# A change to a kernel

A Trainium2 kernel in Tile. Each change is traced through the code before it is run; then its result is given, and at the end why.

## The inputs

From the reference program:

~~~python
kernel_name = 'mk_gnn_preln_d1_gnn_r16_673c24'
~~~

The reference program's inputs, by name, type and shape:

~~~text
x: float32 [1024, 512]
src: int32 [16384]
dst: int32 [16384]
L0_gnn_cond: float32 [16, 256, 512]
L0_gnn_bn_w: float32 [512]
L0_gnn_bn_b: float32 [512]
L0_gnn_gcn_in_w: float32 [512, 512]
L0_gnn_gcn_in_b: float32 [512]
L0_gnn_gcn_out_w: float32 [512, 512]
L0_gnn_gcn_out_b: float32 [512]
L0_gnn_Wq: float32 [4, 512, 512]
L0_gnn_Wk: float32 [4, 512, 512]
L0_gnn_Wv: float32 [4, 512, 512]
L0_gnn_Wo: float32 [4, 512, 512]
L0_gnn_ln2_w: float32 [4, 512]
L0_gnn_ln2_b: float32 [4, 512]
L0_gnn_ln3_w: float32 [4, 512]
L0_gnn_ln3_b: float32 [4, 512]
L0_gnn_geglu_w: float32 [4, 512, 4096]
L0_gnn_geglu_b: float32 [4, 4096]
L0_gnn_ffo_w: float32 [4, 2048, 512]
L0_gnn_ffo_b: float32 [4, 512]
~~~

## The kernel

This version passes the check below.

~~~python
from contextlib import ExitStack
import concourse.bass as bass
import concourse.tile as tile
from concourse import mybir
from concourse.masks import make_identity
from concourse._compat import with_exitstack
F32 = mybir.dt.float32
F16 = mybir.dt.float16
BF16 = mybir.dt.bfloat16
F32R = mybir.dt.float32r
I32 = mybir.dt.int32
AF = mybir.ActivationFunctionType
OP = mybir.AluOpType
AX = mybir.AxisListType
P = 128
EPS = 1e-5
RSQRT_SEED = float(0x5F3759DF)
@with_exitstack
def gnn_kernel(
    ctx: ExitStack,
    tc: tile.TileContext,
    x: bass.AP,
    src: bass.AP,
    dst: bass.AP,
    cond: bass.AP,
    bn_w: bass.AP,
    bn_b: bass.AP,
    gcn_in_w: bass.AP,
    gcn_in_b: bass.AP,
    gcn_out_w: bass.AP,
    gcn_out_b: bass.AP,
    Wq: bass.AP,
    Wk: bass.AP,
    Wv: bass.AP,
    Wo: bass.AP,
    ln2_w: bass.AP,
    ln2_b: bass.AP,
    ln3_w: bass.AP,
    ln3_b: bass.AP,
    geglu_w: bass.AP,
    geglu_b: bass.AP,
    ffo_w: bass.AP,
    ffo_b: bass.AP,
    out: bass.AP,
):
    nc = tc.nc
    N, D = x.shape
    E = src.shape[0]
    BS, M, DC = cond.shape
    L = Wq.shape[0]
    DFF = ffo_w.shape[1]
    H = 8
    DH = D // H
    NB = N // P
    KC = D // P
    HP = H // 2
    ET = E // P
    NPG = N // BS
    NG = NB
    R = DFF // D
    MB = M // P
    assert (D, DC, DH, NPG) == (512, 512, 64, 64) and M == 256
    const = ctx.enter_context(tc.tile_pool(name="const", bufs=1))
    slots = ctx.enter_context(tc.tile_pool(name="slots", bufs=36))
    work = ctx.enter_context(tc.tile_pool(name="work", bufs=10))
    hpool = ctx.enter_context(tc.tile_pool(name="hpool", bufs=1))
    rows = ctx.enter_context(tc.tile_pool(name="rows", bufs=2))
    small = ctx.enter_context(tc.tile_pool(name="small", bufs=4))
    dram = ctx.enter_context(tc.tile_pool(name="dram", bufs=1, space=bass.MemoryType.DRAM))
    psum = ctx.enter_context(tc.tile_pool(name="psum", bufs=8, space=bass.MemoryType.PSUM))
    def bank(name):
        return psum.tile([P, 512], F32, tag="bank", name=name)
    def t512(name, dtype=F32):
        return work.tile([P, 512], dtype, tag="t512", name=name)
    def slot(name):
        return slots.tile([P, 2, 512], F32, tag="slot", name=name)
    def slots_of(n, name):
        return [slot(f"{name}_{i}") for i in range(n)]
    def load_w(w2d, name):
        w = slots_of(2, name)
        for i in range(2):
            load_w.last = nc.sync.dma_start(
                w[i], w2d[2 * i * P:2 * (i + 1) * P, :].rearrange("(k p) f -> p k f", p=P)
            )
        return w
    def load_row(vec, offset, name):
        t = rows.tile([P, D], F32, tag="row", name=name)
        nc.sync.dma_start(
            t, bass.AP(tensor=vec.tensor, offset=vec.offset + offset, ap=[[0, P], [1, D]])
        )
        return t
    def four(t):
        return t.rearrange("p (a b) -> p a b", a=4)
    def rsqrt(var, name, eps=0.0):
        k = var.shape[1]
        def t(n, dtype=F32):
            return small.tile([P, k], dtype, tag=f"rs_{n}{k}", name=f"{n}_{name}",
                              bufs=4 if k == 1 else 2)
        v = t("v")
        nc.vector.tensor_scalar(v, var, float(eps), None, OP.add)
        y = t("y")
        nc.vector.tensor_scalar(y.bitcast(I32), v.bitcast(I32), -0.5, RSQRT_SEED, OP.mult, OP.add)
        for i in range(3):
            a = t("a")
            nc.vector.scalar_tensor_tensor(a, y, -0.5, v, OP.mult, OP.mult)
            b = t("b")
            nc.vector.tensor_tensor(b, a, y, OP.mult)
            y2 = t("y")
            nc.vector.scalar_tensor_tensor(y2, b, 1.5, y, OP.add, OP.mult)
            y = y2
        return y
    def moments(xts, name, kept=None):
        n = len(xts)
        mv = kept
        if mv is None:
            mv = small.tile([P, 2 * n], F32, tag=f"mv{n}", name=f"mv_{name}", bufs=2)
        for i, xt in enumerate(xts):
            st = small.tile([P, 6], F32, tag="st", name=f"st_{name}_{i}")
            nc.vector.bn_stats(st, xt)
            nc.vector.bn_aggr(mv[:, 2 * i:2 * i + 2], st)
        return mv, rsqrt(mv.rearrange("p (n c) -> p n c", c=2)[:, :, 1], name, EPS)
    def scaled(xts, mv, rstd, name, to=None):
        xns = []
        for i, xt in enumerate(xts):
            xn = to[i] if to else t512(f"xn_{name}_{i}")
            nc.vector.tensor_scalar(xn, xt, mv[:, 2 * i:2 * i + 1], rstd[:, i:i + 1],
                                    OP.subtract, OP.mult)
            xns.append(xn)
        return xns
    def normalised(xts, name):
        return scaled(xts, *moments(xts, name), name)
    def transposed(t, name):
        pt = bank(f"tr_{name}")
        for k in range(4):
            transposed.last = nc.tensor.transpose(pt[:, k * P:(k + 1) * P],
                                                  t[:, k * P:(k + 1) * P], ident)
        return pt
    ident = const.tile([P, P], F32, name="ident")
    make_identity(nc, ident)
    ones = const.tile([P, 1], F32, name="ones")
    nc.vector.memset(ones, 1.0)
    cols = const.tile([P, 4 * L * KC + 2 * KC], F32, name="cols")
    gcols = const.tile([P, L * 2 * DFF // P], F32, name="gcols")
    dinv = const.tile([P, NB], F32, name="dinv")
    x_mean = const.tile([P, 2, NB], F32, name="x_mean")
    x_root = const.tile([P, NB], F32, name="x_root")
    c_dram = dram.tile([NB, P, N], F32, name="c_dram")
    left_dram = dram.tile([NB, P, N], F32, name="left_dram")
    LN2W, LN2B, LN3W, LN3B = (i * L * KC for i in range(4))
    BNW = 4 * L * KC
    BNB = BNW + KC
    hall = hpool.tile([P, NB, D], F32, name="hall")
    h = [hall[:, nb, :] for nb in range(NB)]
    cond_dram = dram.tile([NG, P, 7 * 512], F32, name="cond_dram")
    def sums_of_b(t, b11, b12, b21, b22, t1, t2, t4, t_last=None):
        t.tensor_tensor(t1, b12, b11, OP.subtract)
        t.tensor_tensor(b12, b22, b12, OP.subtract)
        t.tensor_tensor(t2, b22, t1, OP.subtract)
        (t_last or t).tensor_tensor(t4, b21, t2, OP.subtract)
    def sums_of_a(t, a11, a12, a21, a22, s1, s2, s4):
        t.tensor_tensor(s1, a21, a22, OP.add)
        t.tensor_tensor(a21, a11, a21, OP.subtract)
        t.tensor_tensor(s2, s1, a11, OP.subtract)
        t.tensor_tensor(s4, a12, s2, OP.subtract)
    def halves_of(t):
        return t.rearrange("p (a b) -> p a b", a=2)
    def cond_blocks(t):
        b = [halves_of(t[i][:, j, :]) for i in range(4) for j in range(2)]
        return [b[0], b[1], b[3], b[6], b[4], b[5], b[2]]
    def turn_cond(g, by=(0, 1)):
        t = slots_of(4, f"ct_0_{g}")
        tiles = raw_conds.pop(g)
        for i, ctile in enumerate(tiles):
            pt = transposed(ctile, f"cond_{g}_{i}")
            r0 = (i % MB) * P
            to = t[i // MB].rearrange("p a (b c) -> p a b c", b=2)[:, :, :, r0:r0 + P]
            of = pt.rearrange("p (a b c) -> p a b c", a=2, b=2)
            if by[i % 2]:
                nc.vector.tensor_copy(to, of)
            else:
                nc.scalar.copy(to, of)
        return t
    def sum_cond(g, t):
        b = [t[i][:, j, :] for i in range(4) for j in range(2)]
        sums_of_b(nc.gpsimd, b[0], b[2], b[1], b[3], b[4], b[5], b[6])
        unsaved.append((g, t))
    def prepare_cond(g):
        t = turn_cond(g)
        sum_cond(g, t)
        return cond_blocks(t)
    unsaved, raw_conds = [], {}
    def fetch_cond(g):
        if g < NG:
            raw_conds[g] = [t512(f"cond_{g}_{i}") for i in range(2 * MB)]
            for i, ctile in enumerate(raw_conds[g]):
                nc.sync.dma_start(
                    ctile, cond[2 * g + i // MB, (i % MB) * P:(i % MB + 1) * P, :]
                )
    def save_conds():
        while unsaved:
            g, t = unsaved.pop()
            for i in range(4):
                to = cond_dram[g][:, 1024 * i:min(1024 * (i + 1), 3584)]
                nc.sync.dma_start(to, t[i].rearrange("p a b -> p (a b)")[:, :to.shape[1]])
    def load_cond(l, g):
        t = slots_of(4, f"ct_{l}_{g}")
        for i in range(4):
            of = cond_dram[g][:, 1024 * i:min(1024 * (i + 1), 3584)]
            nc.sync.dma_start(t[i].rearrange("p a b -> p (a b)")[:, :of.shape[1]], of)
        return cond_blocks(t)
    def next_cond(l, g):
        if g < NG:
            conds[l, g] = load_cond(l, g) if l else prepare_cond(g)
    conds = {}
    def blocks_of_w(w):
        return [w[k][:, :, d * M:(d + 1) * M] for d in range(2) for k in range(2)]
    def multiply(to, left, right, cols_of, start):
        for n, (l0, l1, r0, r1) in enumerate(cols_of):
            at = to if len(cols_of) == 1 else to[:, n * (r1 - r0):(n + 1) * (r1 - r0)]
            for k in range(2):
                nc.tensor.matmul(at, left[:, k, l0:l1], right[:, k, r0:r1],
                                 start=start and n == 0 and k == 0,
                                 stop=n == len(cols_of) - 1 and k == 1, skip_group_check=True)
    def blocks_out(t):
        return [t[d][:, :, b * M:(b + 1) * M] for d in range(2) for b in range(2)]
    def of_k(w, right):
        return lambda i, to, start: multiply(
            to, w[i], right[i], [(c * P, (c + 1) * P, 0, M) for c in range(2)], start)
    def of_v(w, right):
        return lambda i, to, start: multiply(
            to, right[i], w[i], [(c * P, (c + 1) * P, 0, M) for c in range(2)], start)
    def begin(l, g, x, of, s1):
        t = slots_of(2, f"{x}_{l}_{g}")
        a = bank(f"pa_{x}_{l}_{g}")
        of(0, a, True)
        nc.scalar.copy(s1, a)
        yield t, s1
        of(1, a, False)
        nc.scalar.copy(blocks_out(t)[0], halves_of(a))
    graph = ExitStack()
    gp = graph.enter_context(tc.tile_pool(name="graph", bufs=1))
    edges_i = gp.tile([ET, 2, P], I32, name="edges_i")
    nc.sync.dma_start(edges_i[:, 0, :], src.rearrange("(t p) -> t p", p=P))
    nc.scalar.dma_start(edges_i[:, 1, :], dst.rearrange("(t p) -> t p", p=P))
    xs = slots_of(NB // 2, "x")
    xb = [xs[nb // 2][:, nb % 2, :] for nb in range(NB)]
    for nb in range(NB):
        (nc.scalar if nb % 2 else nc.sync).dma_start(xb[nb], x[nb * P:(nb + 1) * P, :])
    fetch_cond(0)
    raw_wk = load_w(Wk[0], "wk_0")
    w_in = load_w(gcn_in_w, "w_in")
    raw_wv = load_w(Wv[0], "wv_0")
    fetch_cond(1)
    ids_f = slot("ids_f").rearrange("p a b -> p (a b)")
    numbered = nc.gpsimd.iota(ids_f, pattern=[[1, N]], base=0, channel_multiplier=0,
                   allow_small_or_imprecise_dtypes=True)
    ids = gp.tile([P, N], F16, name="ids")
    tid = gp.tile([P, 1], I32, name="tid")
    nc.gpsimd.iota(tid, pattern=[[0, 1]], base=0, channel_multiplier=1)
    n_cols = cols.shape[1]
    prow = gp.tile([n_cols, P], F32, name="prow")
    at = 0
    for vec in (ln2_w, ln2_b, ln3_w, ln3_b):
        nc.gpsimd.dma_start(prow[at:at + L * KC, :], vec.rearrange("l (k p) -> (l k) p", p=P))
        at += L * KC
    for vec in (bn_w, bn_b):
        nc.gpsimd.dma_start(prow[at:at + KC, :], vec.rearrange("(k p) -> k p", p=P))
        at += KC
    grow = gp.tile([P, P], F32, name="grow")
    nc.gpsimd.dma_start(grow, geglu_b.rearrange("l (c p) -> (l c) p", p=P))
    WIN = 48
    AHEAD = (WIN - N // ET) // 2
    first_of = [min(max(t * (N // ET) - AHEAD, 0), N - WIN) for t in range(ET)]
    edges_f = gp.tile([ET, 3, P], F32, name="edges_f")
    nc.vector.tensor_copy(edges_f[:, 2, :], edges_i[:, 1, :])
    first = gp.tile([P, 2], F32, name="first")
    nc.vector.tensor_scalar(first[:, 0:1], tid, float(N // ET), float(-AHEAD), OP.mult, OP.add)
    nc.vector.tensor_scalar(first[:, 0:1], first[:, 0:1], 0.0, float(N - WIN), OP.max, OP.min)
    nc.vector.tensor_scalar(first[:, 1:2], first[:, 0:1], float(WIN), None, OP.add)
    part_i = gp.tile([ET, 2, P], I32, name="part_i")
    nc.vector.tensor_scalar(part_i[:, 0, :], edges_i[:, 0, :], P - 1, None, OP.bitwise_and)
    nc.vector.tensor_scalar(part_i[:, 1, :], edges_i[:, 0, :], 7, None, OP.logical_shift_right)
    high = gp.tile([ET, P], F32, name="high")
    nc.vector.tensor_copy(high, part_i[:, 1, :])
    nc.vector.tensor_copy(edges_f[:, 0, :], part_i[:, 0, :])
    nc.vector.scalar_tensor_tensor(edges_f[:, 1, :], high, float(WIN), edges_f[:, 2, :],
                                   OP.mult, OP.add)
    nc.vector.tensor_scalar(edges_f[:, 1, :], edges_f[:, 1, :], first[:, 0:1], None, OP.subtract)
    ends = gp.tile([P, 2], F32, name="ends")
    nc.vector.tensor_reduce(ends[:, 0:1], edges_f[:, 2, :], AX.X, OP.min)
    nc.vector.tensor_reduce(ends[:, 1:2], edges_f[:, 2, :], AX.X, OP.max)
    outside = gp.tile([P, 2], F32, name="outside")
    nc.vector.tensor_tensor(outside[:, 0:1], ends[:, 0:1], first[:, 0:1], OP.is_lt)
    outside_last = nc.vector.tensor_tensor(outside[:, 1:2], ends[:, 1:2], first[:, 1:2], OP.is_ge)
    pe = bank("edges")
    for i in range(2):
        nc.tensor.transpose(pe[:, i * P:(i + 1) * P], edges_f[:, i, :], ident)
    pout = bank("outside")
    nc.tensor.matmul(pout[:1, :2], ones, outside, start=True, stop=True)
    pc = bank("pc")
    nc.tensor.transpose(pc[:, :n_cols], prow, ident[:n_cols, :n_cols])
    pg = bank("pg")
    nc.tensor.transpose(pg[:, :P], grow, ident)
    edges_t = gp.tile([P, 2, ET], F32, name="edges_t")
    nc.scalar.copy(edges_t, pe[:, :2 * P].rearrange("p (a b) -> p a b", a=2))
    low_t, key_t = edges_t[:, 0, :], edges_t[:, 1, :]
    minus_low = gp.tile([P, ET], F32, name="minus_low")
    nc.scalar.mul(minus_low, pe[:, :P], -1.0)
    n_out = gp.tile([1, 2], F32, name="n_out")
    nc.vector.tensor_copy(n_out, pout[:1, :2])
    total_out = gp.tile([1, 1], I32, name="total_out")
    nc.vector.tensor_tensor(total_out, n_out[:, 0:1], n_out[:, 1:2], OP.add)
    nc.scalar.copy(cols, pc[:, :n_cols])
    nc.scalar.copy(gcols, pg[:, :P])
    ids_made = nc.scalar.copy(ids, ids_f)
    (_, load_act, load_pe, load_dve, _), (unsorted,) = nc.values_load_multi_w_load_instructions(total_out, min_val=0,
                                                                   max_val=2 * P)
    with tc.issue_after(load_pe.ins), tc.issue_after(load_act.ins):
        turned = [turn_cond(0, (0, 0))]
    cond_turned = transposed.last
    h0T = [slots_of(2, f"h0T{i}") for i in range(2)]
    with tc.issue_after(outside_last.ins):
        mean, root = moments(xb, "x", x_mean.rearrange("p a b -> p (a b)"))
    with tc.issue_after(numbered.ins):
        nc.gpsimd.tensor_copy(x_root, root)
    for nb, xn in enumerate(scaled(xb, mean, root, "x", xb)):
        with tc.issue_after(cond_turned.ins):
            pt = transposed(xn, f"x{nb}")
        c0 = (nb % 4) * P
        for k in range(2):
            with tc.issue_after(ids_made.ins):
                nc.scalar.activation(h0T[nb // 4][k][:, :, c0:c0 + P],
                                     four(pt)[:, 2 * k:2 * k + 2, :], AF.Relu)
    bmv = small.tile([P, KC, 2], F32, tag="bmv", name="bmv", bufs=1)
    bst = small.tile([P, KC, 2, 6], F32, tag="bst", name="bst", bufs=1)
    for i in range(2):
        for k in range(KC):
            nc.vector.bn_stats(bst[:, k, i, :], h0T[i][k // 2][:, k % 2, :])
    for k in range(KC):
        nc.vector.bn_aggr(bmv[:, k, :], bst[:, k, :, :].rearrange("p a b -> p (a b)"))
    brs = rsqrt(bmv[:, :, 1], "bn", EPS)
    bscale, bmean, bshift = (small.tile([P, KC], F32, tag=f"{n}", name=f"{n}", bufs=1)
                             for n in ("bscale", "bmean", "bshift"))
    nc.vector.tensor_tensor(bscale, brs, cols[:, BNW:BNW + KC], OP.mult)
    nc.vector.tensor_tensor(bmean, bmv[:, :, 0], bscale, OP.mult)
    nc.vector.tensor_tensor(bshift, cols[:, BNB:BNB + KC], bmean, OP.subtract)
    for i in range(2):
        for k in range(KC):
            hk = h0T[i][k // 2][:, k % 2, :]
            if k % 2:
                scaled_last = nc.vector.tensor_scalar(hk, hk, bscale[:, k:k + 1],
                                                      bshift[:, k:k + 1], OP.mult, OP.add)
            else:
                shifted_last = nc.scalar.activation(hk, hk, AF.Identity, bias=bshift[:, k:k + 1],
                                                    scale=bscale[:, k:k + 1])
    def project_steps(nb, hT, w, name, emit):
        ph = bank(f"hw_{name}_{nb}")
        c0 = (nb % 4) * P
        for k in range(KC):
            nc.tensor.matmul(ph, hT[nb // 4][k // 2][:, k % 2, c0:c0 + P],
                             w[k // 2][:, k % 2, :], start=(k == 0), stop=(k == KC - 1),
                             skip_group_check=True)
            yield
        emit(nb, ph)
    def project_block(*args):
        for _ in project_steps(*args):
            pass
    def rows_of(name):
        pairs = slots_of(NB // 2, name)
        return [pairs[nb // 2][:, nb % 2, :] for nb in range(NB)]
    def by_sources(t):
        return t.rearrange("p a (s n) -> p (a s) n", n=P)
    C = slots_of(NB, "c")
    counts = [by_sources(c.bitcast(F32R)) for c in C]
    ident_16 = gp.tile([P, P], BF16, name="ident_16")
    nc.gpsimd.tensor_copy(ident_16, ident)
    sums = slot("sums")
    sums_t = sums.rearrange("p a b -> p (a b)")
    pdeg = bank("deg")
    HALF = P // 2
    def degrees(d, of, part):
        nc.vector.tensor_tensor(part, of[:, 0, :], of[:, 1, :], OP.add)
        nc.vector.tensor_tensor(part[:, :2 * P], part[:, :2 * P], part[:, 2 * P:], OP.add)
        of_d = sums_t[:, d * P:(d + 1) * P]
        nc.vector.tensor_tensor(of_d, part[:, :P], part[:, P:2 * P], OP.add)
        nc.tensor.matmul(pdeg[:, d:d + 1], of_d, ones, start=True, stop=True,
                         skip_group_check=True)
    def low_hot(t, name):
        hot = gp.tile([P, P], BF16, tag="low", name=name, bufs=5)
        nc.vector.tensor_scalar(hot, ids[:, :P], low_t[:, t:t + 1], None, OP.is_equal)
        return hot
    def low_hots(t, n):
        off = gp.tile([P, n, P], BF16, tag="off", name=f"off_{t}", bufs=2)
        for i in range(n):
            nc.scalar.activation(off[:, i, :], ids[:, :P], AF.Abs, bias=minus_low[:, t + i:t + i + 1])
        nc.scalar.activation(off, off, AF.Relu, bias=1.0, scale=-1.0)
        return [off[:, i, :] for i in range(n)]
    acc, counted, lows = {}, {}, {}
    def touched(t):
        f = first_of[t]
        return range(f // HALF, (f + WIN - 1) // HALF + 1)
    def count(t):
        if t % 8 == 0:
            lows.update(zip(range(t + 4, t + 8), low_hots(t + 4, 4)))
        low = lows.pop(t) if t in lows else low_hot(t, f"lo_{t}")
        hot = gp.tile([P, NB, WIN], BF16, tag="hot", name=f"hot_{t}", bufs=10)
        nc.vector.tensor_scalar(hot.rearrange("p s n -> p (s n)"), ids[:, :NB * WIN],
                                key_t[:, t:t + 1], None, OP.is_equal)
        for j in touched(t):
            begun = j in acc
            if not begun:
                acc[j] = bank(f"cs_{j}")
            done = t + 1 == ET or j not in touched(t + 1)
            n0, n1 = max(first_of[t], j * HALF), min(first_of[t] + WIN, (j + 1) * HALF)
            to = acc[j].rearrange("p (s n) -> p s n", n=HALF)
            if done:
                nc.tensor.matmul(to[:, j // 2, :], ident_16,
                                 ident_16[:, j % 2 * HALF:(j % 2 + 1) * HALF],
                                 start=False, stop=False, skip_group_check=True)
            nc.tensor.matmul(to[:, :, n0 - j * HALF:n1 - j * HALF],
                             low, hot[:, :, n0 - first_of[t]:n1 - first_of[t]],
                             start=not begun, stop=done, skip_group_check=True)
            if done:
                nc.scalar.copy(counts[j // 2][:, :, j % 2 * HALF:(j % 2 + 1) * HALF], to)
                counted[j] = t
        for j, when in list(counted.items()):
            if t - when >= 8:
                if j % 2:
                    degrees(j // 2, C[j // 2], t512(f"part_{j // 2}"))
                del counted[j]
    def count_any():
        pe = bank("edges_any")
        for i, of in enumerate((edges_f[:, 2, :], high)):
            nc.tensor.transpose(pe[:, i * P:(i + 1) * P], of, ident)
        both = hall[:, 0, :2 * ET].rearrange("p (a t) -> p a t", a=2)
        nc.vector.tensor_copy(both, pe[:, :2 * P].rearrange("p (a b) -> p a b", a=2))
        masks = by_sources(hall[:, 1:3, :])
        for s in range(NB):
            nc.vector.tensor_scalar(masks[:, s, :], both[:, 1, :], float(s), None, OP.is_equal)
        for quarter in range(4):
            of = [bank(f"ca_{quarter}_{s}") for s in range(4)]
            n0 = quarter * 2 * P
            for t in range(ET):
                low = low_hot(t, f"la_{quarter}_{t}")
                for s in range(NB):
                    hot = gp.tile([P, 2 * P], BF16, tag="hot", name=f"ha_{quarter}_{t}_{s}",
                                  bufs=10)
                    nc.vector.tensor_scalar(hot, ids[:, n0:n0 + 2 * P], both[:, 0, t:t + 1],
                                            masks[:, s, t:t + 1], OP.is_equal, OP.mult)
                    c0 = s % 2 * 2 * P
                    nc.tensor.matmul(of[s // 2][:, c0:c0 + 2 * P], low, hot,
                                     start=(t == 0 and s % 2 == 0),
                                     stop=(t == ET - 1 and s % 2 == 1), skip_group_check=True)
            for q in range(2):
                d = 2 * quarter + q
                c0 = (d % 2 * 2 + q) * P
                nc.tensor.matmul(of[d // 2][:, c0:c0 + P], ident_16, ident_16,
                                 start=False, stop=True, skip_group_check=True)
            whole = [hall[:, 3:5, :], hall[:, 5:7, :]]
            for s in range(4):
                for i in range(2):
                    for q in range(2):
                        nc.scalar.copy(by_sources(whole[q])[:, 2 * s + i, :],
                                       of[s][:, (2 * i + q) * P:(2 * i + q + 1) * P])
            for q in range(2):
                d = 2 * quarter + q
                degrees(d, whole[q], hall[:, 7, :])
                nc.scalar.copy(C[d].bitcast(F32R), whole[q])
                nc.vector.tensor_tensor(whole[q], whole[q], C[d], OP.subtract)
                nc.sync.dma_start(left_dram[d].rearrange("p (a b) -> p a b", a=2), whole[q])
        root = rsqrt(pdeg[:, :NB], "deg_any")
        begin_h()
        add_left(sums, [hs_in], h, root, "in")
    def begin_h():
        nc.sync.dma_start(hall, bass.AP(tensor=gcn_in_b.tensor, offset=gcn_in_b.offset,
                                        ap=[[0, P], [0, NB], [1, D]]))
    def add_left(left, parts, to, root, name):
        for d in range(NB):
            nc.sync.dma_start(left.rearrange("p a b -> p (a b)"), left_dram[d])
            pl = bank(f"left_{name}_{d}")
            for s in range(NB):
                of = by_sources(left)[:, s, :]
                if len(parts) == 1:
                    nc.vector.tensor_scalar(of, of, root[:, s:s + 1], None, OP.mult)
                for i, part in enumerate(parts):
                    nc.tensor.matmul(pl, of, part[s], start=(s == 0 and i == 0),
                                     stop=(s == NB - 1 and i == len(parts) - 1))
            nc.vector.scalar_tensor_tensor(to[d], pl, root[:, d:d + 1], to[d], OP.mult, OP.add)
    begin_h()
    hs_in = rows_of("hs_in")
    steps = (step for nb in range(NB)
             for step in project_steps(nb, h0T, w_in, "in",
                                       lambda nb, ph: nc.scalar.copy(hs_in[nb], ph)))
    firsts = slot("firsts")
    conds[0, 0] = cond_blocks(turned[0])
    begun = list(begin(0, 0, "kT", of_k(blocks_of_w(raw_wk), conds[0, 0]), firsts[:, 0, :]))
    first_values = begin(0, 0, "v", of_v(blocks_of_w(raw_wv), conds[0, 0]), firsts[:, 1, :])
    turned.append(turn_cond(1, (0, 0)))
    conds[0, 1] = cond_blocks(turned[1])
    with ExitStack() as behind:
        for begun_by in (scaled_last, shifted_last):
            behind.enter_context(tc.issue_after(begun_by.ins))
        for t in range(ET):
            if t % (ET // (NB * KC)) == 0:
                next(steps)
            count(t)
        for _ in steps:
            pass
        begun.append(next(first_values))
        with tc.issue_after(load_dve.ins):
            for j in counted:
                if j % 2:
                    degrees(j // 2, C[j // 2], t512(f"part_{j // 2}"))
    with tc.If(unsorted > 0):
        count_any()
    root = rsqrt(pdeg[:, :NB], "deg")
    for _ in first_values:
        pass
    def of_twelve_bits(rows):
        return [t.bitcast(F32R) for t in rows]
    def aggregate(parts, name, emit):
        for ds in [(0, 1), *((d,) for d in range(2, NB))]:
            pa = [bank(f"agg_{name}_{d}") for d in ds]
            for s in range(NB):
                for d, to in zip(ds, pa):
                    for i, part in enumerate(parts):
                        nc.tensor.matmul(to, counts[d][:, s, :], part[s],
                                         start=(s == 0 and i == 0),
                                         stop=(s == NB - 1 and i == 1))
            for d, to in zip(ds, pa):
                emit(d, to)
    graph.close()
    parts_pool = graph.enter_context(tc.tile_pool(name="parts", bufs=NB))
    high_rows = [parts_pool.tile([P, 512], F32, tag="high", name=f"high_{nb}") for nb in range(NB)]
    parts_in = of_twelve_bits(high_rows), of_twelve_bits(rows_of("hs_low"))
    for nb in range(NB):
        own, hi = hs_in[nb], high_rows[nb]
        if nb == NB - 1:
            nc.scalar.mul(own, own, root[:, nb:nb + 1])
            nc.scalar.copy(parts_in[0][nb], own)
            last_low = nc.gpsimd.tensor_tensor(parts_in[1][nb], own, hi, OP.subtract)
        else:
            nc.scalar.mul(parts_in[0][nb], own, root[:, nb:nb + 1])
            nc.vector.scalar_tensor_tensor(parts_in[1][nb], own, root[:, nb:nb + 1], hi,
                                           OP.mult, OP.subtract)
    nc.gpsimd.tensor_copy(dinv, root)
    with tc.issue_after(last_low.ins):
        sum_cond(0, turned[0])
    def into_h(d, pa):
        nc.vector.scalar_tensor_tensor(h[d], pa, root[:, d:d + 1], h[d], OP.mult, OP.add)
    def acc_tile(name):
        return accs.tile([P, 512], F32, tag="acc", name=name)
    def norm(blocks, name):
        return dict(zip(blocks, normalised([h[nb] for nb in blocks], name)))
    def turn(xn, to_halves, c0, wcol, bcol, name, by=(0, 1)):
        pt = transposed(xn, name)
        for k in range(KC):
            to = to_halves[k // 2][:, k % 2, c0:c0 + P]
            of = pt[:, k * P:(k + 1) * P]
            w, b = cols[:, wcol + k:wcol + k + 1], cols[:, bcol + k:bcol + k + 1]
            if by[k % 2]:
                nc.vector.tensor_scalar(to, of, w, b, OP.mult, OP.add)
            else:
                nc.scalar.activation(to, of, AF.Identity, bias=b, scale=w)
    def weight_sums(w, name):
        s = slots_of(2, name)
        blk = blocks_of_w(w)
        s1, s2, s4 = (halves_of(s[i // 2][:, i % 2, :]) for i in range(3))
        sums_of_a(nc.gpsimd, *blk, s1, s2, s4)
        return [blk[0], blk[1], s4, blk[3], s1, s2, blk[2]]
    def seven(name, product, c11, c12, c21, c22, s1=None):
        b, c, d = (bank(f"{n}_{name}") for n in ("pb", "pc", "pd"))
        begun = s1 is not None
        if not begun:
            a = bank(f"pa_{name}")
            product(0, a, True)
            s1 = acc_tile(f"s1_{name}")
            nc.scalar.copy(s1, a)
        product(5, b, True)
        u2 = acc_tile(f"u2_{name}")
        nc.vector.tensor_tensor(u2, b, s1, OP.add)
        product(6, c, True)
        u3 = acc_tile(f"u3_{name}")
        nc.vector.tensor_tensor(u3, c, u2, OP.add)
        product(4, d, True)
        nc.vector.tensor_tensor(c22, halves_of(d), halves_of(u3), OP.add)
        if not begun:
            product(1, a, False)
            nc.scalar.copy(c11, halves_of(a))
        product(3, c, False)
        nc.vector.tensor_tensor(c21, halves_of(c), halves_of(u2), OP.add)
        product(2, d, False)
        return nc.vector.tensor_tensor(c12, halves_of(d), halves_of(u2), OP.add)
    def keys(l, g, wk, begun=None):
        kT, s1 = begun or (slots_of(2, f"kT_{l}_{g}"), None)
        return kT, seven(f"k_{l}_{g}", of_k(wk, conds[l, g]), *blocks_out(kT), s1)
    def values(l, g, wv, begun=None):
        v, s1 = begun or (slots_of(2, f"v_{l}_{g}"), None)
        v11, v21, v12, v22 = blocks_out(v)
        seven(f"v_{l}_{g}", of_v(wv, conds.pop((l, g))), v11, v12, v21, v22, s1)
        return v
    def kv(l, g, wk, wv, between=lambda: None):
        kT, _ = keys(l, g, wk)
        between()
        return kT, values(l, g, wv)
    def scores(l, g, qT, kT):
        c0 = (g % 4) * P
        probs = []
        banks = [bank(f"sc_{l}_{g}_{u}") for u in range(4)]
        for c2 in range(2):
            for a in range(2):
                for j in range(2):
                    pj = slice(j * DH, (j + 1) * DH)
                    for b in range(2):
                        nc.tensor.matmul(
                            banks[2 * c2 + j][b * NPG:(b + 1) * NPG, a * M:(a + 1) * M],
                            qT[g // 4][c2][pj, a, c0 + b * NPG:c0 + (b + 1) * NPG],
                            kT[c2][pj, a, b * M:(b + 1) * M], start=True, stop=True)
        for u in range(4):
            ps3 = banks[u].rearrange("p (a m) -> p a m", a=2)
            nmax = small.tile([P, 2], F32, tag="nmax", name=f"nmax_{l}_{g}_{u}")
            nc.vector.tensor_reduce(nmax, ps3, AX.X, OP.max, negate=True)
            pr = t512(f"pr_{l}_{g}_{u}")
            pr3 = pr.rearrange("p (a m) -> p a m", a=2)
            tot = small.tile([P, 2], F32, tag="tot", name=f"tot_{l}_{g}_{u}")
            for a in range(2):
                nc.scalar.activation(pr3[:, a, :], ps3[:, a, :], AF.Exp,
                                     bias=nmax[:, a:a + 1], accum_out=tot[:, a:a + 1])
            inv = small.tile([P, 2], F32, tag="inv", name=f"inv_{l}_{g}_{u}")
            nc.vector.reciprocal(inv, tot)
            for a in range(2):
                nc.vector.tensor_scalar(pr3[:, a, :], pr3[:, a, :], inv[:, a:a + 1], None, OP.mult)
            probs.append(pr)
        return probs
    def mix(l, g, probs, v, between=lambda: None):
        oT = t512(f"oT_{l}_{g}")
        po = bank(f"po_{l}_{g}")
        def weigh(c2, pTs):
            for a in range(2):
                c = 2 * c2 + a
                for b in range(2):
                    for m in range(MB):
                        for j in range(2):
                            n0 = c * P + b * NPG
                            at = (a * MB + m) * P + b * NPG
                            nc.tensor.matmul(
                                po[j * DH:(j + 1) * DH, n0:n0 + NPG],
                                v[b][:, m, c * P + j * DH:c * P + (j + 1) * DH],
                                pTs[j][:, at:at + NPG],
                                start=(m == 0), stop=(m == MB - 1))
        last = None
        for c2 in range(2):
            pTs = []
            for j in range(2):
                u = 2 * c2 + j
                pt = transposed(probs[u], f"pr_{l}_{g}_{u}")
                pT = t512(f"pT_{l}_{g}_{u}")
                if j:
                    nc.vector.tensor_copy(pT, pt)
                else:
                    nc.scalar.copy(pT, pt)
                pTs.append(pT)
            if last is not None:
                between()
                weigh(*last)
            last = (c2, pTs)
        weigh(*last)
        nc.vector.tensor_copy(oT, po)
        return oT
    def attn_out(l, g, oT, wo):
        pw = bank(f"pw_{l}_{g}")
        for c in range(HP):
            nc.tensor.matmul(pw, oT[:, c * P:(c + 1) * P], wo[c // 2][:, c % 2, :],
                             start=(c == 0), stop=(c == HP - 1))
        nc.vector.tensor_tensor(h[g], pw, h[g], OP.add)
    def order7(blk, s1, s2, s4):
        return [blk[0], blk[1], s4, blk[3], s1, s2, blk[2]]
    def load_geglu(l, r):
        return [load_w(geglu_w[l][:, r * D:(r + 1) * D], f"wval_{l}_{r}"),
                load_w(geglu_w[l][:, DFF + r * D:DFF + (r + 1) * D], f"wgate_{l}_{r}")]
    def load_out(l, r):
        return load_w(ffo_w[l][r * D:(r + 1) * D, :], f"wff_{l}_{r}")
    def geglu_weights(l, r, wval, wgate):
        s = slots_of(3, f"ges_{l}_{r}")
        sums_of_a(nc.gpsimd, *wval, *wgate, *s)
        return order7([*wval, *wgate], *s)
    def out_weights(t, l, r, wff):
        s = slots_of(2, f"wffs_{l}_{r}")
        b11, b12, b21, b22 = (wff[k][:, :, d * M:(d + 1) * M] for k in range(2) for d in range(2))
        t1, t2, t4 = (halves_of(s[i // 2][:, i % 2, :]) for i in range(3))
        sums_of_b(t, b11, b12, b21, b22, t1, t2, t4)
        return [b11, b21, b22, t4, t1, t2, b12]
    class Quad:
        def __init__(self, l, r, c, left, right, fT):
            self.n, self.c, self.fT = f"{l}_{r}_{c}", c, fT
            self.cv = l * 2 * DFF // P + r * KC + c
            self.left, self.right = left, right
        def product(self, i, to, start):
            multiply(to, self.left[i], self.right[i],
                     [(self.c * P, (self.c + 1) * P, 0, 512)], start)
        def first(self):
            self.a = bank(f"ga_{self.n}")
            self.product(0, self.a, True)
            self.s1 = acc_tile(f"gs1_{self.n}")
            nc.scalar.copy(self.s1, self.a)
        def second(self):
            self.product(1, self.a, False)
        def gate(self, pre, name):
            cg = self.cv + DFF // P
            nc.scalar.activation(pre, pre, AF.Gelu, bias=gcols[:, cg:cg + 1])
        def rest(self):
            n, c, bias = self.n, self.c, gcols[:, self.cv:self.cv + 1]
            pb, pc, pd = (bank(f"{x}_{n}") for x in ("gb", "gc", "gd"))
            self.product(5, pb, True)
            u2 = acc_tile(f"gu2_{n}")
            nc.vector.tensor_tensor(u2, pb, self.s1, OP.add)
            self.product(6, pc, True)
            u3 = acc_tile(f"gu3_{n}")
            nc.vector.tensor_tensor(u3, pc, u2, OP.add)
            self.product(4, pd, True)
            g1 = t512(f"g1_{n}")
            nc.vector.tensor_tensor(g1, pd, u3, OP.add)
            self.gate(g1, n)
            self.product(3, pc, False)
            g0 = t512(f"g0_{n}")
            nc.vector.tensor_tensor(g0, pc, u2, OP.add)
            self.gate(g0, n)
            self.product(2, pd, False)
            v1 = acc_tile(f"gv1_{n}")
            nc.vector.scalar_tensor_tensor(v1, pd, bias, u2, OP.add, OP.add)
            f0, f1 = (self.fT[i][c // 2][:, c % 2, :] for i in range(2))
            nc.vector.tensor_tensor(f1, v1, g1, OP.mult)
            return lambda: nc.vector.scalar_tensor_tensor(f0, self.a, bias, g0, OP.add, OP.mult)
    def quads_of(l, r, left, right):
        fT = [slots_of(2, f"fT_{l}_{r}_{i}") for i in range(2)]
        return fT, slots_of(3, f"fs_{l}_{r}"), [Quad(l, r, c, left, right, fT) for c in range(KC)]
    def geglu(quads, fT, s, begun, beside=lambda c: None):
        for c, q in enumerate(quads):
            if not begun:
                q.first()
            last = q.rest()
            if not begun:
                q.second()
            last()
            k = c % 2
            beside(c)
            a11, a12, a21, a22 = (fT[i][j][:, k, :] for i in range(2) for j in range(2))
            s1, s2, s4 = (x[:, k, :] for x in s)
            if c < 2:
                nc.vector.tensor_tensor(a21, a11, a21, OP.subtract)
            else:
                nc.vector.tensor_tensor(s2, a22, a21, OP.subtract)
                nc.vector.tensor_tensor(s1, s2, a11, OP.add)
                nc.vector.tensor_tensor(s4, a12, s2, OP.subtract)
        return order7([*fT[0], *fT[1]], *s)
    def ffn_out(l, r, s, left, right, last):
        n = f"{l}_{r}_{s}"
        t = nc.vector if last else nc.gpsimd
        a, b, c, d = (bank(f"{x}_{n}") for x in ("fa", "fb", "fc", "fd"))
        h11, h12, h21, h22 = (hall[:, 4 * i + 2 * s:4 * i + 2 * s + 2, j * M:(j + 1) * M]
                              for i in range(2) for j in range(2))
        def product(i, to, start):
            multiply(to, left[i], right[i],
                     [((2 * s + q) * P, (2 * s + q + 1) * P, 0, M) for q in range(2)], start)
        product(0, a, True)
        s1 = acc_tile(f"fs1_{n}")
        nc.scalar.copy(s1, a)
        product(6, c, True)
        s7 = acc_tile(f"fs7_{n}")
        nc.scalar.copy(s7, c)
        product(4, d, True)
        nc.vector.tensor_tensor(h22, halves_of(d), h22, OP.add)
        product(5, b, True)
        u2 = acc_tile(f"fu2_{n}")
        nc.vector.tensor_tensor(u2, b, s1, OP.add)
        t.tensor_tensor(h21, halves_of(u2), h21, OP.add)
        t.tensor_tensor(h12, halves_of(u2), h12, OP.add)
        t.tensor_tensor(s7, s7, u2, OP.add)
        t.tensor_tensor(h22, halves_of(s7), h22, OP.add)
        product(1, a, False)
        nc.vector.tensor_tensor(h11, halves_of(a), h11, OP.add)
        product(3, c, False)
        nc.vector.tensor_tensor(h21, halves_of(c), h21, OP.add)
        product(2, d, False)
        nc.vector.tensor_tensor(h12, halves_of(d), h12, OP.add)
    xns = {}
    def into_h_and_norm(d, pa):
        into_h(d, pa)
        if d in (1, 3):
            ready_first(0, [d - 1, d])
    def ready_first(l, blocks):
        for i in range(0, len(blocks), 2):
            pair = blocks[i:i + 2]
            xns.update({nb: h[nb] for nb in pair} if l == L else norm(pair, f"ln2_{l}_{pair[0]}"))
    def turn_first(l, blocks):
        for nb in blocks:
            xn, c0 = xns.pop(nb), nb % 4 * P
            if l < L:
                turn(xn, lnT[nb // 4], c0, LN2W + l * KC, LN2B + l * KC, f"ln2_{l}_{nb}")
            else:
                pt = transposed(xn, f"hT_{nb}")
                for k in range(2):
                    nc.scalar.copy(lnT[nb // 4][k][:, :, c0:c0 + P],
                                   four(pt)[:, 2 * k:2 * k + 2, :])
    lnT = [slots_of(2, f"ln2T_0_{i}") for i in range(2)]
    aggregate(parts_in, "in", into_h_and_norm)
    graph.close()
    accs = ctx.enter_context(tc.tile_pool(name="accs", bufs=6))
    def load_rest(l):
        return (load_w(Wq[l], f"wq_{l}"), load_w(Wo[l], f"wo_{l}"),
                load_row(ffo_b, l * D, f"ffb_{l}"))
    def load_projections(l):
        wk, wv = load_w(Wk[l], f"wk_{l}"), load_w(Wv[l], f"wv_{l}")
        wk, wv = weight_sums(wk, f"wks_{l}"), weight_sums(wv, f"wvs_{l}")
        next_cond(l, 0)
        return (wk, wv, *load_rest(l))
    def load_last():
        w = load_w(gcn_out_w, "w_out")
        bias = load_row(gcn_out_b, 0, "bias_out")
        again = slots_of(NB, "ce")
        for d in range(NB):
            counts[d] = by_sources(again[d].bitcast(F32R))
            nc.gpsimd.dma_start(again[d].bitcast(F32R).rearrange("p a b -> p (a b)"), c_dram[d])
        return w, bias
    projections = (weight_sums(raw_wk, "wks_0"), weight_sums(raw_wv, "wvs_0"), *load_rest(0))
    sum_cond(1, turned[1])
    with tc.issue_after(load_w.last.ins):
        for d in range(NB):
            nc.sync.dma_start(c_dram[d], C[d].rearrange("p a b -> p (a b)"))
    for l in range(L):
        wk, wv, wq, wo, ffb = projections
        if l:
            kv_next = kv(l, 0, wk, wv, lambda: ready_first(l, left_to_turn[2:]))
            turn_first(l, left_to_turn)
            next_cond(l, 1)
        else:
            kT, last_key = keys(0, 0, wk, begun[0])
            with tc.issue_after(last_key.ins):
                ready_first(0, [4, 5])
                turn_first(0, [0, 1, 2, 3])
                kv_next = kT, values(0, 0, wv, begun[1])
                ready_first(0, [6, 7])
            turn_first(0, [4, 5])
            kT_1, _ = keys(0, 1, wk)
            turn_first(0, [6, 7])
        qT = []
        for i in range(2):
            qt = slots_of(2, f"qT_{l}_{i}")
            for c in range(HP):
                pq = bank(f"pq_{l}_{i}_{c}")
                for k in range(KC):
                    nc.tensor.matmul(pq, wq[k // 2][:, k % 2, c * P:(c + 1) * P],
                                     lnT[i][k // 2][:, k % 2, :],
                                     start=(k == 0), stop=(k == KC - 1))
                nc.scalar.mul(qt[c // 2][:, c % 2, :], pq, DH ** -0.5)
            qT.append(qt)
        ln3T = [slots_of(2, f"ln3T_{l}_{i}") for i in range(2)]
        ln3S = slots_of(3, f"ln3S_{l}")
        right = [ln3T[0][0], ln3T[0][1], ln3T[1][1], ln3S[2], ln3S[0], ln3S[1], ln3T[1][0]]
        def ln3_norm(nb):
            ln3_scale(nb, moments([h[nb]], f"ln3_{l}_{nb}"))
        def ln3_bias(nb, t=nc.gpsimd):
            t.tensor_tensor(h[nb], h[nb], ffb, OP.add)
        def ln3_scale(nb, of, biased=True):
            xns[nb], = scaled([h[nb]], *of, f"ln3_{l}_{nb}")
            if biased:
                ln3_bias(nb)
        def ln3_turn(nb, by=(0, 1)):
            turn(xns.pop(nb), ln3T[nb // 4], nb % 4 * P, LN3W + l * KC, LN3B + l * KC,
                 f"ln3_{l}_{nb}", by)
        def ln3_sums(t, nb):
            c0 = nb % 4 * P
            of = [ln3T[i][k][:, :, c0:c0 + P] for k in range(2) for i in range(2)]
            sums_of_b(t, *of, *(x[:, :, c0:c0 + P] for x in ln3S), nc.gpsimd)
        oT = None
        for g in range(NG - 1):
            kT, v = kv_next
            if g == NG - 2:
                raw = load_geglu(l, 0)
            if l == 0:
                fetch_cond(g + 2)
            probs = scores(l, g, qT, kT)
            if g:
                attn_out(l, g - 1, oT, wo)
            if g == NG - 2:
                kv_next = kv(l, g + 1, wk, wv, lambda: ln3_norm(g - 1))
                left = geglu_weights(l, 0, *raw)
            elif g:
                of = moments([h[g - 1]], f"ln3_{l}_{g - 1}")
                kv_next = kv(l, g + 1, wk, wv, lambda: ln3_scale(g - 1, of))
            elif l:
                kv_next = kv(l, 1, wk, wv)
            else:
                kv_next = kT_1, values(0, 1, wv)
            save_conds()
            next_cond(l, g + 2)
            if g:
                ln3_turn(g - 1)
                if g - 1 >= 4:
                    ln3_sums(nc.gpsimd, g - 1)
            oT = mix(l, g, probs, v)
        g = NG - 1
        kT, v = kv_next
        fT, fS, quads = quads_of(l, 0, left, right)
        probs = scores(l, g, qT, kT)
        attn_out(l, g - 1, oT, wo)
        quads[0].first()
        quads[1].first()
        oT = mix(l, g, probs, v, quads[2].first)
        ln3_norm(g - 1)
        attn_out(l, g, oT, wo)
        ln3_scale(g, moments([h[g]], f"ln3_{l}_{g}"), False)
        quads[3].first()
        quads[0].second()
        ln3_turn(g - 1, (0, 0))
        ln3_sums(nc.vector, g - 1)
        quads[1].second()
        ln3_turn(g, (1, 1))
        ln3_sums(nc.vector, g)
        ln3_bias(g, nc.vector)
        quads[2].second()
        quads[3].second()
        last = l == L - 1
        lnT = None
        base, fetched = [], {}
        def fetch_x(nb):
            fetched[nb] = t512(f"x_again_{nb}")
            nc.sync.dma_start(fetched[nb], x[nb * P:(nb + 1) * P, :])
        def base_of(nb):
            if nb + 1 < NB:
                fetch_x(nb + 1)
            xt = fetched.pop(nb)
            mean = x_mean[:, nb // 4, nb % 4 * 2:nb % 4 * 2 + 2]
            xn, = scaled([xt], mean, x_root[:, nb:nb + 1], f"again_{nb}")
            nc.vector.scalar_tensor_tensor(base[nb], xn, 0.0, xt, OP.max, OP.add)
        for r in range(R):
            if r:
                wff = out_weights(nc.gpsimd, l, r, raw_out)
            else:
                raw_out = load_out(l, 0)
            if r + 1 < R:
                raw = load_geglu(l, r + 1)
            if r:
                fT, fS, quads = quads_of(l, r, left, right)
                beside = lambda c: None
                if last and r >= R - 2:
                    beside = lambda c: base_of(4 * (r - R + 2) + c)
            else:
                if last:
                    base.extend(rows_of("base"))
                    fetch_x(0)
                wff = []
                beside = lambda c: wff.extend(
                    out_weights(nc.vector, l, 0, raw_out) if c == 2 else [])
            fT = geglu(quads, fT, fS, not r, beside)
            if r + 1 < R:
                raw_out = load_out(l, r + 1)
                left = geglu_weights(l, r + 1, *raw)
                for s in range(2):
                    ffn_out(l, r, s, fT, wff, False)
            else:
                lnT = [slots_of(2, f"ln2T_{l + 1}_{i}") for i in range(2)]
                if last:
                    w_out, bias_out = load_last()
                else:
                    projections = load_projections(l + 1)
                ffn_out(l, r, 0, fT, wff, True)
                ready_first(l + 1, [0, 1, 4, 5])
                ffn_out(l, r, 1, fT, wff, True)
                turn_first(l + 1, [0, 1, 4, 5])
                left_to_turn = [2, 3, 6, 7]
                ready_first(l + 1, left_to_turn[:2])
    ready_first(L, left_to_turn[2:])
    turn_first(L, left_to_turn)
    for nb in range(NB):
        nc.gpsimd.tensor_tensor(base[nb], base[nb], bias_out, OP.add)
    hs_out = [rows_of("hs_high_out"), rows_of("hs_low_out")]
    parts_out = [of_twelve_bits(rows) for rows in hs_out]
    def into_parts(nb, ph):
        nc.scalar.mul(parts_out[0][nb], ph, dinv[:, nb:nb + 1])
        nc.vector.scalar_tensor_tensor(parts_out[1][nb], ph, dinv[:, nb:nb + 1],
                                       hs_out[0][nb], OP.mult, OP.subtract)
    def into_out(d, pa):
        ot = t512(f"ot_{d}")
        nc.vector.scalar_tensor_tensor(ot, pa, dinv[:, d:d + 1], base[d], OP.mult, OP.add)
        nc.sync.dma_start(out[d * P:(d + 1) * P, :], ot)
    for nb in range(NB):
        project_block(nb, lnT, w_out, "out", into_parts)
    with tc.If(unsorted > 0):
        add_left(slot("left_out"), hs_out, base, dinv, "out")
    aggregate(parts_out, "out", into_out)
_INS = [
    "x", "src", "dst", "L0_gnn_cond", "L0_gnn_bn_w", "L0_gnn_bn_b",
    "L0_gnn_gcn_in_w", "L0_gnn_gcn_in_b", "L0_gnn_gcn_out_w", "L0_gnn_gcn_out_b",
    "L0_gnn_Wq", "L0_gnn_Wk", "L0_gnn_Wv", "L0_gnn_Wo",
    "L0_gnn_ln2_w", "L0_gnn_ln2_b", "L0_gnn_ln3_w", "L0_gnn_ln3_b",
    "L0_gnn_geglu_w", "L0_gnn_geglu_b", "L0_gnn_ffo_w", "L0_gnn_ffo_b",
]
def kernel(**inputs):
    import numpy as _np
    import concourse.bacc as _bacc
    import concourse.tile as _tile
    from concourse import mybir as _mybir
    from concourse.bass_utils import run_bass_kernel_spmd as _run
    nc = _bacc.Bacc("TRN2", target_bir_lowering=False, num_devices=1)
    arrays, args = {}, []
    for name in _INS:
        a = _np.ascontiguousarray(inputs[name])
        arrays[f"in_{name}_dram"] = a
        args.append(
            nc.dram_tensor(
                f"in_{name}_dram", a.shape, _mybir.dt.from_np(a.dtype), kind="ExternalInput"
            ).ap()
        )
    shape = tuple(inputs["x"].shape)
    args.append(
        nc.dram_tensor("out_0_dram", shape, _mybir.dt.float32, kind="ExternalOutput").ap()
    )
    with _tile.TileContext(nc) as tc:
        gnn_kernel(tc, *args)
    r = _run(nc, [arrays], core_ids=[0])
    return r.results[0]["out_0_dram"]
~~~

## The check

Each version is built for the chip and then run in the instruction-level simulator with its race detector on. The run must end, and the outputs must be finite and agree with the reference within bounds. A version can fail by a data race, a semaphore race, a deadlock, NaN or inf, wrong values, a read of memory that it has not written, or a refusal by the build. The simulator fills memory that was never written with NaN and refuses most reads of bytes that still belong to an earlier tile. Tile gives a tile its slot at its first write; tiles of one tag take their slots in the order in which the code first writes them, while other ready work may be reordered; a deadlock over slots is found when the kernel is built.

## Change 1, to the kernel above

~~~diff
--- before.py
+++ after.py
@@ -1,4 +1,4 @@
-from contextlib import ExitStack
+from contextlib import ExitStack, contextmanager
 import concourse.bass as bass
 import concourse.tile as tile
 from concourse import mybir
@@ -68,6 +68,15 @@
     small = ctx.enter_context(tc.tile_pool(name="small", bufs=4))
     dram = ctx.enter_context(tc.tile_pool(name="dram", bufs=1, space=bass.MemoryType.DRAM))
     psum = ctx.enter_context(tc.tile_pool(name="psum", bufs=8, space=bass.MemoryType.PSUM))
+    @contextmanager
+    def waiting_for(ins, engine):
+        traced = nc.cur_bb.bb.instructions
+        n = len(traced)
+        yield
+        for i in traced[n:]:
+            if i.engine == engine:
+                tc.add_manual_dep(i, ins.ins.name, mybir.DependencyInfo(
+                    mybir.DependencyClass.Sync, mybir.DependencyReason.DATA))
     def bank(name):
         return psum.tile([P, 512], F32, tag="bank", name=name)
     def t512(name, dtype=F32):
@@ -97,7 +106,7 @@
             return small.tile([P, k], dtype, tag=f"rs_{n}{k}", name=f"{n}_{name}",
                               bufs=4 if k == 1 else 2)
         v = t("v")
-        nc.vector.tensor_scalar(v, var, float(eps), None, OP.add)
+        rsqrt.first = nc.vector.tensor_scalar(v, var, float(eps), None, OP.add)
         y = t("y")
         nc.vector.tensor_scalar(y.bitcast(I32), v.bitcast(I32), -0.5, RSQRT_SEED, OP.mult, OP.add)
         for i in range(3):
@@ -248,9 +257,9 @@
         (nc.scalar if nb % 2 else nc.sync).dma_start(xb[nb], x[nb * P:(nb + 1) * P, :])
     fetch_cond(0)
     raw_wk = load_w(Wk[0], "wk_0")
+    fetch_cond(1)
     w_in = load_w(gcn_in_w, "w_in")
     raw_wv = load_w(Wv[0], "wv_0")
-    fetch_cond(1)
     ids_f = slot("ids_f").rearrange("p a b -> p (a b)")
     numbered = nc.gpsimd.iota(ids_f, pattern=[[1, N]], base=0, channel_multiplier=0,
                    allow_small_or_imprecise_dtypes=True)
@@ -514,8 +523,9 @@
     with tc.If(unsorted > 0):
         count_any()
     root = rsqrt(pdeg[:, :NB], "deg")
-    for _ in first_values:
-        pass
+    with waiting_for(rsqrt.first, mybir.EngineType.PE):
+        for _ in first_values:
+            pass
     def of_twelve_bits(rows):
         return [t.bitcast(F32R) for t in rows]
     def aggregate(parts, name, emit):
~~~

### Trace

1. The diff, hunk by hunk.
- Hunk 1 imports `contextmanager`.
- Hunk 2 adds `waiting_for`, which puts a Sync DATA edge to `ins` on each instruction of `engine` traced inside the block. No buffer is touched.
- Hunk 3 stores the first VectorE instruction of each `rsqrt` call in `rsqrt.first`.
- Hunk 4 moves `fetch_cond(1)` ahead of the loads of `w_in` and `raw_wv`: four `t512` tiles (pool `work`, bufs=10), four `nc.sync` DMAs.
- Hunk 5 wraps the draining of `first_values` in `waiting_for(rsqrt.first, PE)`: bank `pa_v_0_0`, bank `deg`, tile `v_0_0_0`.

2. Hunk 3. Which instruction is `rsqrt.first` when hunk 5 reads it? `count_any` calls `rsqrt(pdeg[:, :NB], "deg_any")` inside the `If`. The line `root = rsqrt(pdeg[:, :NB], "deg")` follows and overwrites the attribute. The target is `tensor_scalar(v, pdeg[:, :8], 0.0, None, add)` on VectorE, traced after the `If`, in the same stretch as the drained generator. Operands and values are unchanged.

3. Hunk 5, what is traced in the block. `begun.append(next(first_values))` already ran `of(0, a, True)` and `nc.scalar.copy(s1, a)`. The drain runs `of(1, a, False)` and `nc.scalar.copy(blocks_out(t)[0], halves_of(a))`. `multiply` has two entries in `cols_of` and two k each: (n0,k0) and (n0,k1) write `a[:, 0:256]`, (n1,k0) and (n1,k1) write `a[:, 256:512]`. These four matmuls get the edge. The ScalarE copy is skipped by `i.engine == engine`. The generator takes no new tile here, as `t` and `a` were made before the yield.

4. Does the new edge close a cycle? The target reads `pdeg`, written by `nc.tensor.matmul(pdeg[:, d:d + 1], of_d, ones, ...)` in `degrees`, all traced before or inside the `If`. It writes `v`, tag `rs_v8`, bufs=2. Earlier tiles of that tag come from `moments(xb, "x")` and `"deg_any"`; their readers are VectorE instructions in the same `rsqrt` calls, none of which read `a` or `v_0_0`. Nothing the target needs depends on the four matmuls. The edge points backwards in trace order, to an instruction whose own inputs lie further back, so the graph stays acyclic.

5. Banks across the `If`. `pdeg` and `pa_v_0_0` are live across it in both versions, since the drain was already traced after the `If`. `count_any` takes `edges_any`, four `ca_` banks and `left_` banks in turn; that demand is not altered. After the `If`, `a` is freed later by the time of one VectorE instruction. `aggregate` first asks for two banks; with `a` and `pdeg` held, six of eight are free.

6. Accumulation in `a`. `start=False` matmuls add where the written bits are set, as the Trainium skill page "PSUM — Partial Sum Buffer" states, and a `first_mm` clears only the bank holding its own output. `a` is a full [128, 512] fp32 tile, one bank, held throughout. The `degrees` matmuls with `start=True` write bank `deg`. Delaying the second product leaves the bits of `a` as product 0 set them: the first matmul cleared the bank, (n1,k0) overwrote columns 256 to 511, all bits are set. The write-after-read on `nc.scalar.copy(s1, a)` is tracked by Tile as before; the manual edge adds to it and removes nothing.

7. Hunk 2 as code. `tc.add_manual_dep(from_inst, to_name, DependencyInfo(...))` has the documented argument order. `ins.ins.name` matches the uses `load_pe.ins` and `numbered.ins`. Three points rest on builder code that is not printed: the path `nc.cur_bb.bb.instructions`, whether `traced` is a live list or a copy, and the member `DependencyClass.Sync`. If `traced` is a copy, `traced[n:]` is empty, no edge is added and the kernel behaves as before. If it is live, step 4 applies. Either case gives the same values; the spelling is a residual risk that the printed lines do not settle.

8. Hunk 4, slots of `t512`. `MB = 2`, so each `fetch_cond` takes four tiles. Trace order of the tag before the change: `cond_0_0..3`, `cond_1_0..3`, then `part_*` in `count`. Between the old and new position stand only `load_w(gcn_in_w)` and `load_w(Wv[0])`, which write tag `slot`. The order of first writes within `t512` is the same: eight of ten slots, two left for `part_*`. Within `slot` the order is also the same: `x_0..3`, `wk_0_0..1`, `w_in_0..1`, `wv_0_0..1`, ten of 36 at that point.

9. Can the moved DMAs block the sync queue ahead of loads that are needed? At that point the `work` pool holds four tiles, so tiles five to eight get free slots with no release to wait for. Their source is the input `cond[2 + i // 2, (i % 2) * 128 : ...]`: i=0 gives `cond[2, 0:128]`, i=1 `cond[2, 128:256]`, i=3 `cond[3, 128:256]`. The indices depend on g and i only. `w_in` and `raw_wv` arrive four DMAs later and wait on no new slot or data.

10. Readers of the moved data. `turn_cond(1, (0, 0))` pops `raw_conds[1]`, set at the earlier position and still present. Its transposes read tiles written by those DMAs under the same tile names, so Tile makes them wait for completion. `project_steps` on `w_in` and `of_v` on `raw_wv` likewise wait on their own DMAs.

11. Does the move change `load_w.last`? `fetch_cond` does not set it. Its only use, `tc.issue_after(load_w.last.ins)`, comes after `load_rest(0)`, where it names the last DMA of `wo_0` in both versions.

12. Space. No tile is added or resized, and no pool changes.

13. Weighing. The move of `fetch_cond(1)` keeps the write order of both tags and all indices. The riskiest new item is the Sync edge from the four matmuls on `pa_v_0_0` to the first read of `pdeg` after the `If`. It is closed by `root = rsqrt(pdeg[:, :NB], "deg")` standing before the block, with inputs that do not depend on those matmuls. No race, cycle or value change follows from the printed lines. What remains is a possible build error in the unprinted interfaces of step 7. The version is expected to pass.

Verdict before the run: it passes the check (chance of passing: 80 in 100).

### Result

The version deadlocked.

~~~text
DeadlockException: Deadlock detected!
Tile ffb_2_22269 (needed by I-22270, InstDMACopy from kernel.py::97) is waiting for a slot of tag 'row' of pool 'rows' (bufs=2); all of that tag's slots are held by ffb_0_15249, ffb_1_18780.
Tile edges_any_1303 (needed by I-1302, BassTileConditionalBlock from kernel.py::523) is waiting for a slot of tag 'bank' of pool 'psum' (bufs=8); only 2 of that tag's slots are held (by deg_412, pa_v_0_0_1291), but this control-flow block can't start until as many are free as its body uses.
If the tiles on a line above must be live at the same time, raise bufs= for their tag or give some of them another tag.
  line 1029, in kernel: with _tile.TileContext(nc) as tc:
~~~

## Trying a fix

The message's second line is the root: `edges_any`, in the conditional block, needs more than the six of eight banks left beside `deg` and `pa_v_0_0`. Product 0 fills `pa_v_0_0` before the `If`; its last reader is the copy in the drain. Unchained, the drain can run before the block, likely leaving seven free banks. `with waiting_for(rsqrt.first, mybir.EngineType.PE):` ties the drain to `tensor_scalar` on `pdeg`, which must follow the block that adds to `deg`. So block waits for bank, bank for drain, drain for block. The `row` line (`ffb_2` behind `ffb_0`, `ffb_1`) is likely its consequence. A repair must leave `pa_v_0_0` unwritten before the block. Starting the product inside `waiting_for` does so and keeps the new edge; an earlier target would give up that wait.

~~~diff
--- before.py
+++ after.py
@@ -516,5 +516,4 @@
         for _ in steps:
             pass
-        begun.append(next(first_values))
         with tc.issue_after(load_dve.ins):
             for j in counted:
@@ -525,4 +524,5 @@
     root = rsqrt(pdeg[:, :NB], "deg")
     with waiting_for(rsqrt.first, mybir.EngineType.PE):
+        begun.append(next(first_values))
         for _ in first_values:
             pass
~~~

All eight matmuls on `pa_v_0_0` now follow the root's first instruction, so before the block only `deg` stays held, leaving seven banks. `begun[1]` is still set before `values` reads it, and `conds[0, 0]` and `raw_wv` are altered only later. The first copy into `firsts[:, 1, :]` moves too, writing the same values. The main risk is that the block's unprinted bank demand or later slot order needs something else; the old version's pass makes that unlikely. Chance of passing: 87 in 100.

The patched version passed the check.

The run confirms that the deadlock is gone with the new edge kept. Six free banks were too few for the block, and with `deg` held the patched block had at most seven, so seven were enough; how the builder arrives at its count is not printed. The patched version was not run on a chip. The patch cures the fault for the check, and gives up product 0's overlap with counting. "adds to `deg`" is false: the block's `degrees` matmuls overwrite it. "must leave `pa_v_0_0` unwritten" is too: releasing it before the block would do.

## Why change 1 failed

The deciding rule, as the message puts it: a control-flow block can't start until as many slots are free as its body uses, though here, with `deg` held, seven free banks were enough. A slot release is therefore an input of `tc.If(unsorted > 0)`, though no data edge shows it. The body names 25 bank tiles of its own (1 `edges_any`, 16 `ca_`, 8 `left_in_`) and also uses `deg`; the count it reserves is not printed.

Before the change, trace position after the `If` did not protect or pin these lines. Nothing tied the drain to the block, so Tile could schedule it earlier and free the bank.

On a chip. The build stops while the instructions are being ordered, so no program exists and nothing reaches a chip.

The trace in hindsight. Step 5 went wrong: "`pdeg` and `pa_v_0_0` are live across it in both versions, since the drain was already traced after the `If`." It took trace position for schedule position. In the passing kernel the drain's matmuls depend only on `raw_wv`, `conds[0, 0]` and the copy into `s1`, so they could run before the block. The step also said the body takes banks "in turn" and never asked what an `If`, scheduled as one unit, needs free at entry.

Step 4's "Nothing the target needs depends on the four matmuls" holds for data edges only: the target needs the `If`, and the `If` needs the slot that those matmuls help to release. Step 13's "No race, cycle or value change follows" is false for the same reason, and so is step 7's "Either case gives the same values": with a live list the version cannot be built.

Step 5's "freed later by the time of one VectorE instruction" is false as well: with the edge, `a` cannot be freed until the whole block has run. Step 3's "The generator takes no new tile here" is false too, though it does not bear on the deadlock: the copy in the drain is the first write of `v_0_0_0`, and Tile gives a tile its slot at its first write.

The deadlock indicates that step 7's edge was in fact added. The trace named no second fault, and the patched version keeps the `fetch_cond(1)` move.

To carry over. When a dependency, manual or tracked, makes the last users of a tile begun before a `tc.If` wait for an instruction that depends on that block, the tile is pinned across it. Count the slots of that tag still free at entry against what the body uses, and include slot releases when searching for a cycle.
